# A change to a kernel

A Trainium2 kernel in raw Bass. Each change is traced through the code before it is run; then its result is given, and at the end why.

## The inputs

The reference program's inputs, by name, type and shape:

~~~text
dense_ctx: float32 [512, 16]
ids: int32 [512, 32]
tbl_0: float32 [1250, 32]
tbl_1: float32 [12500, 32]
tbl_2: float32 [125000, 32]
tbl_3: float32 [12500, 32]
tbl_4: float32 [125000, 32]
tbl_5: float32 [12500, 32]
tbl_6: float32 [12500, 32]
tbl_7: float32 [1000, 32]
tbl_8: float32 [1000, 32]
tbl_9: float32 [12500, 32]
tbl_10: float32 [1000, 32]
tbl_11: float32 [125000, 32]
tbl_12: float32 [125000, 32]
tbl_13: float32 [12500, 32]
tbl_14: float32 [125000, 32]
tbl_15: float32 [125000, 32]
tbl_16: float32 [1000, 32]
tbl_17: float32 [1000, 32]
tbl_18: float32 [12500, 32]
tbl_19: float32 [1000, 32]
tbl_20: float32 [125000, 32]
tbl_21: float32 [1250, 32]
tbl_22: float32 [1000, 32]
tbl_23: float32 [1000, 32]
tbl_24: float32 [1250, 32]
tbl_25: float32 [1250, 32]
tbl_26: float32 [1250, 32]
tbl_27: float32 [1250, 32]
tbl_28: float32 [1000, 32]
tbl_29: float32 [1250, 32]
tbl_30: float32 [1250, 32]
tbl_31: float32 [1000, 32]
W_top1: float32 [272, 512]
b_top1: float32 [512]
W_top2: float32 [512, 256]
b_top2: float32 [256]
W_top3: float32 [256, 1]
L0_rec_filter_0: float32 [1, 1024, 128]
L0_rec_filter_1: float32 [1, 4096, 128]
~~~

## The kernel

This version passes the check below.

~~~python
from contextlib import ExitStack
import numpy as np
import concourse.bass as bass
from concourse import mybir
BATCH, FIELDS, DIM, MAPS = 512, 32, 32, 128
DENSE, HID1, HID2 = 16, 512, 256
P = 128
TILES = BATCH // P
D_GROUP = 4
GROUPS_TILE = DIM // D_GROUP
GROUPS = TILES * GROUPS_TILE
CHUNKS = GROUPS * D_GROUP
SHIFTS = FIELDS // 2
TAIL = FIELDS // 2
KQ = SHIFTS * FIELDS // P
BANK = 512
H_BANK = BANK // MAPS
HQ = FIELDS // H_BANK
TAIL_ROWS = 4 * TAIL
ACT_BANKS = (0, 2, 4, 6)
DVE_BANKS = tuple(hq for hq in range(HQ) if hq not in ACT_BANKS)
ACT_C, DVE_C = len(ACT_BANKS), len(DVE_BANKS)
ACT_N, DVE_N = D_GROUP * ACT_C, D_GROUP * DVE_C
ACT_RING, DVE_RING, PROD_RING = 2, 4, 2 * ACT_C
STT_N = DVE_N * H_BANK
SUM_N = 2 * D_GROUP
assert ACT_C == 4 and ACT_N % ACT_RING == 0 and DVE_N % DVE_RING == 0 and ACT_N % PROD_RING == 0
TURN_AT = (2, 7)
EVACUATE_AT = (3, 0)
PAIRS_AT = {(0, 3): 0, (0, 5): 1, (0, 7): 2, (1, 3): 3}
LOADS = 2 * (P // FIELDS)
L1_AT = {(1, 1): 0, (1, 5): 1, (2, 1): 2, (2, 5): 3, (2, 7): 4}
HIGH_AT, LOW_AT = (3, 0), (3, 1)
BLOCKS = 4
F_BLOCK = FIELDS // BLOCKS
GATHER_CHUNKS = 22
EARLY = slice(0, TILES - 1)
LATE = slice(TILES - 1, TILES)
def mlp_part(tiles):
    return 0 if tiles == EARLY else 1
def cin_tower(nc, dense, ids, tables, w_top1, b_top1, w_top2, b_top2, w_top3, w0_a, w0_b, w1, out):
    f32, f32r, i32 = mybir.dt.float32, mybir.dt.float32r, mybir.dt.int32
    ALU, ACT = mybir.AluOpType, mybir.ActivationFunctionType
    with ExitStack() as ctx:
        def sb(name, shape, dt=f32):
            return ctx.enter_context(nc.sbuf_tensor("sb_" + name, shape, dt))
        def sem(name):
            return ctx.enter_context(nc.semaphore(name))
        ids_sb = sb("ids", [P, TILES, FIELDS], i32)
        ids_next = sb("ids_next", [P, FIELDS], i32)
        rows_next = sb("rows_next", [P, FIELDS, DIM])
        emb = sb("emb", [P, DIM, FIELDS])
        xs = sb("xs", [P, 2, D_GROUP, FIELDS])
        tail_raw = sb("tail_raw", [P, D_GROUP, TAIL])
        tails = sb("tails", [P, 2, D_GROUP * TAIL_ROWS], f32r)
        tails_t = sb("tails_t", [P, 2 * P], f32r)
        x_rows = sb("x_rows", [P, 2, P])
        x_t = sb("x_t", [P, P])
        x_own = sb("x_own", [P, D_GROUP * P])
        pairs = sb("pairs", [P, KQ, D_GROUP * P])
        w0m = sb("w0m", [P, KQ, MAPS])
        w0m_b = sb("w0m_b", [P, KQ, MAPS])
        w0t = sb("w0t", [P, MAPS])
        w0t_b = sb("w0t_b", [P, MAPS])
        w0t_hi = sb("w0t_hi", [P, MAPS], f32r)
        w0t_r = sb("w0t_r", [P, 2, MAPS], f32r)
        ident = sb("ident", [P, P])
        ident_r = sb("ident_r", [P, P], f32r)
        c1_hi = sb("c1_hi", [P, 2, D_GROUP * P], f32r)
        c1_lo = sb("c1_lo", [P, 2, D_GROUP * P], f32r)
        w1_raw = sb("w1_raw", [P, FIELDS, MAPS])
        w1_hi = sb("w1_hi", [P, FIELDS * MAPS], f32r)
        w1_lo = sb("w1_lo", [P, FIELDS * MAPS], f32r)
        prod = sb("prod", [P, PROD_RING, BANK])
        gpair = sb("gpair", [P, 2 * BANK])
        gsum = sb("gsum", [P, D_GROUP, BANK])
        gfold = sb("gfold", [P, D_GROUP, BANK // 2])
        acc = sb("acc", [P, 2, D_GROUP, 2 * MAPS])
        c2 = sb("c2", [P, D_GROUP, MAPS])
        s1 = sb("s1", [P, TILES, D_GROUP * P])
        s2 = sb("s2", [P, TILES, D_GROUP * MAPS])
        wt1 = sb("wt1", [P, 2, HID1])
        wt1_d = sb("wt1_d", [DENSE, HID1])
        wt2 = sb("wt2", [P, HID1 // P, HID2])
        wt3 = sb("wt3", [P, HID2 // P])
        bt1 = sb("bt1", [P, HID1 // P])
        bt2 = sb("bt2", [P, HID2 // P])
        dense_sb = sb("dense", [P, TILES, DENSE])
        dense_t = sb("dense_t", [DENSE, BATCH])
        f1 = sb("f1", [P, BATCH])
        f2b = sb("f2b", [P, TILES, MAPS])
        f2 = sb("f2", [P, BATCH])
        s_half = sb("s_half", [P, 2, TILES, 2 * P])
        h1 = sb("h1", [P, HID1 // P, BATCH])
        h2 = sb("h2", [P, HID2 // P, BATCH])
        y_sb = sb("y", [1, BATCH])
        banks = [ctx.enter_context(nc.psum_tensor(f"bank{i}", [P, BANK], f32)) for i in range(8)]
        ps_turn, ps_c1 = banks[0], banks[1]
        ps_act, ps_dve = banks[2:2 + ACT_RING], banks[2 + ACT_RING:]
        ids_in, w0_in, w1_in, mlp_in = map(sem, ("ids_in", "w0_in", "w1_in", "mlp_in"))
        sums_zeroed = sem("sums_zeroed")
        ids_staged, emb_first, emb_ready, settled = map(sem, ("ids_staged", "emb_first", "emb_ready", "settled"))
        gathered = [sem(f"gathered_{i}") for i in range(BLOCKS)]
        ident_steps, ident_ready, w0_steps, w1_hi_ready, w1_lo_ready = map(sem, ("ident_steps", "ident_ready", "w0_steps", "w1_hi_ready", "w1_lo_ready"))
        xs_ready, row_steps, pairs_ready, tail_used = map(sem, ("xs_ready", "row_steps", "pairs_ready", "tail_used"))
        turned, evacuated, l1_done = map(sem, ("turned", "evacuated", "l1_done"))
        written, spread, sp_settled = map(sem, ("written", "spread", "sp_settled"))
        hi_ready, lo_ready, c1_free = map(sem, ("hi_ready", "lo_ready", "c1_free"))
        act_full, dve_full, products, stt_done = map(sem, ("act_full", "dve_full", "products", "stt_done"))
        sums, folded, final_steps = map(sem, ("sums", "folded", "final_steps"))
        mlp_fold, mlp_turned, mlp_copied = map(sem, ("mlp_fold", "mlp_turned", "mlp_copied"))
        h1_full, h1_ready, h2_full, h2_ready = map(sem, ("h1_full", "h1_ready", "h2_full", "h2_ready"))
        y_full, y_ready, stored = map(sem, ("y_full", "y_ready", "stored"))
        ROW_STEPS = 4
        W0_DMAS, MLP_DMAS = 4, 7
        turned_x = nc.dram_tensor("turned_x", (2, 2 * FIELDS, D_GROUP * P), f32).ap()
        block = ctx.enter_context(nc.Block())
        @block.sync
        def _(sp):
            sp.dma_start(ids_sb[:, :, :], ids.rearrange("(t p) f -> p t f", p=P)).then_inc(ids_in, 16)
            sp.dma_start(w1_raw[:, :, :], w1.rearrange("(h m) n -> m h n", m=MAPS)).then_inc(w1_in, 16)
            sp.dma_start(wt1[:, :, :], w_top1[0:2 * P, :].rearrange("(k p) n -> p k n", p=P)).then_inc(mlp_in, 16)
            sp.dma_start(wt1_d[:, :], w_top1[2 * P:2 * P + DENSE, :]).then_inc(mlp_in, 16)
            sp.dma_start(wt2[:, :, :], w_top2.rearrange("(k p) n -> p k n", p=P)).then_inc(mlp_in, 16)
            sp.dma_start(wt3[:, :], w_top3.rearrange("(k p) o -> p (k o)", p=P),
                         allow_slow_non_contiguous=True).then_inc(mlp_in, 16)
            sp.dma_start(bt1[:, :], b_top1.rearrange("(k p) -> p k", p=P),
                         allow_slow_non_contiguous=True).then_inc(mlp_in, 16)
            sp.dma_start(bt2[:, :], b_top2.rearrange("(k p) -> p k", p=P),
                         allow_slow_non_contiguous=True).then_inc(mlp_in, 16)
            sp.dma_start(dense_sb[:, :, :], dense.rearrange("(t p) f -> p t f", p=P)).then_inc(mlp_in, 16)
            def spread_rows(n, parity):
                slot, row = turned_x[parity], D_GROUP * P
                if not isinstance(n, int) or n >= 2:
                    sp.wait_ge(spread, 16 * LOADS * (n - 1))
                    sp.sem_inc(sp_settled, 1)
                sp.wait_ge(evacuated, 2 * n + 1)
                sp.sem_inc(sp_settled, 1)
                for half in range(2):
                    dst = bass.AP(slot.tensor, slot.offset + half * FIELDS * row, [[P, D_GROUP], [row, FIELDS], [1, P]])
                    sp.dma_start(dst, x_t[:, :]).then_inc(written, 16)
                sp.wait_ge(written, 32 * (n + 1))
                sp.sem_inc(sp_settled, 1)
                if not isinstance(n, int) or n >= 1:
                    sp.wait_ge(pairs_ready, KQ * n)
                    sp.sem_inc(sp_settled, 1)
                for a in range(P // FIELDS):
                    sp.dma_start(x_own[a * FIELDS:(a + 1) * FIELDS, :], slot[0:FIELDS, :]).then_inc(spread, 16)
                if not isinstance(n, int) or n >= 1:
                    sp.wait_ge(l1_done, n)
                    sp.sem_inc(sp_settled, 1)
                for a in range(P // FIELDS):
                    src = bass.AP(slot.tensor, slot.offset + a * row, [[row, FIELDS], [P // FIELDS * row, KQ], [1, row]])
                    sp.dma_start(pairs[a * FIELDS:(a + 1) * FIELDS, :, :], src).then_inc(spread, 16)
            spread_rows(0, 0)
            spread_rows(1, 1)
            with sp.Fori(1, GROUPS // 2) as i:
                spread_rows(2 * i, 0)
                spread_rows(2 * i + 1, 1)
            sp.wait_ge(y_ready, 2)
            sp.dma_start(out.rearrange("b o -> o b"), y_sb[:, :]).then_inc(stored, 16)
            sp.wait_ge(stored, 16)
        @block.gpsimd
        def _(pool):
            def wait(semaphore, value):
                if not isinstance(value, int) or value > 0:
                    pool.wait_ge(semaphore, value)
            def settle():
                pool.sem_inc(settled, 1)
            def gather(src_ids, f):
                nc.gpsimd.indirect_dma_start(
                    out=rows_next[:, f, :], out_offset=None, in_=tables[f],
                    in_offset=bass.IndirectOffsetOnAxis(ap=src_ids, axis=0)).then_inc(gathered[f // F_BLOCK], 16)
            def switch_tile(t):
                for block_sem in gathered:
                    pool.wait_ge(block_sem, 16 * F_BLOCK * (t + 1))
                pool.wait_ge(xs_ready, GROUPS_TILE * t)
                pool.wait_ge(row_steps, ROW_STEPS * GROUPS_TILE * t)
                settle()
                nc.gpsimd.tensor_copy(emb[:, :, :], rows_next[:, :, :].rearrange("p f d -> p d f")).then_inc(emb_ready, 1)
                pool.wait_ge(emb_ready, t)
                settle()
            def stage_rows(n, parity, d0):
                x = emb[:, d0:d0 + D_GROUP, :]
                twice = lambda ap: ap.unsqueeze(2).to_broadcast([P, D_GROUP, 2, TAIL])
                x_a, x_b = twice(x[:, :, 0:TAIL]), twice(x[:, :, TAIL:2 * TAIL])
                slots = tails[:, parity, :].rearrange("p (d a s h) -> p d a s h", d=D_GROUP, a=2, s=2)
                wait(row_steps, ROW_STEPS * n)
                settle()
                nc.gpsimd.tensor_copy(x_rows[:, parity, :].rearrange("p (d f) -> p d f", d=D_GROUP), x).then_inc(row_steps, 1)
                nc.gpsimd.tensor_tensor(out=tail_raw[:, :, :], in0=x[:, :, 0:TAIL], in1=x[:, :, TAIL:2 * TAIL],
                                        op=ALU.mult).then_inc(row_steps, 1)
                nc.gpsimd.tensor_tensor(out=slots[:, :, :, 0, :], in0=x_a, in1=x_b, op=ALU.mult).then_inc(row_steps, 1)
                pool.wait_ge(row_steps, ROW_STEPS * n + 3)
                nc.gpsimd.tensor_tensor(out=slots[:, :, :, 1, :], in0=twice(tail_raw[:, :, :]),
                                        in1=slots[:, :, :, 0, :].bitcast(f32), op=ALU.subtract).then_inc(row_steps, 1)
            def stage_scalars(d0, parity):
                nc.gpsimd.tensor_copy(xs[:, parity, :, :], emb[:, d0:d0 + D_GROUP, 0:FIELDS]).then_inc(xs_ready, 1)
            def add_products(g, c):
                wait(sums, SUM_N * g + 2 * c)
                if c == 0:
                    wait(folded, g)
                pool.wait_ge(products, ACT_N * g + ACT_C * (c + 1))
                both = prod[:, (c % 2) * ACT_C:(c % 2 + 1) * ACT_C, :].rearrange("p k n -> p (k n)")
                nc.gpsimd.tensor_tensor(out=gpair[:, :], in0=both[:, 0:2 * BANK], in1=both[:, 2 * BANK:4 * BANK],
                                        op=ALU.add).then_inc(sums, 1)
                pool.wait_ge(sums, SUM_N * g + 2 * c + 1)
                nc.gpsimd.tensor_tensor(out=gsum[:, c, :], in0=gpair[:, 0:BANK], in1=gpair[:, BANK:2 * BANK],
                                        op=ALU.add).then_inc(sums, 1)
            def fold(g):
                pool.wait_ge(sums, SUM_N * (g + 1))
                wait(final_steps, 3 * g)
                nc.gpsimd.tensor_tensor(out=gfold[:, :, :], in0=gsum[:, :, 0:BANK // 2], in1=gsum[:, :, BANK // 2:BANK],
                                        op=ALU.add).then_inc(folded, 1)
            nc.gpsimd.memset(ident[:, :], 0.0).then_inc(ident_steps, 1)
            pool.wait_ge(ident_steps, 1)
            nc.gpsimd.affine_select(out=ident[:, :], in_=ident[:, :], compare_op=ALU.not_equal, fill=1.0, base=0,
                                    pattern=[[-1, P]], channel_multiplier=1).then_inc(ident_steps, 1)
            pool.wait_ge(ids_in, 16)
            for f in range(FIELDS):
                gather(ids_sb[:, 0, f:f + 1], f)
            pool.wait_ge(emb_first, BLOCKS)
            stage_rows(0, 0, 0)
            stage_scalars(0, 0)
            stage_rows(1, 1, D_GROUP)
            def batch_tile(t, last):
                for j in range(GROUPS_TILE):
                    g = GROUPS_TILE * t + j
                    for c in range(D_GROUP):
                        q = D_GROUP * j + c
                        if not last:
                            if q == 0:
                                nc.gpsimd.tensor_copy(ids_next[:, :], ids_sb[:, t + 1, :]).then_inc(ids_staged, 1)
                                pool.wait_ge(ids_staged, t + 1)
                                settle()
                            if q < GATHER_CHUNKS:
                                for f in range(q * FIELDS // GATHER_CHUNKS, (q + 1) * FIELDS // GATHER_CHUNKS):
                                    gather(ids_next[:, f:f + 1], f)
                        if c == 1 and not (last and j == GROUPS_TILE - 1):
                            wait(products, ACT_N * g)
                            wait(stt_done, STT_N * g)
                            settle()
                            stage_scalars(D_GROUP * ((j + 1) % GROUPS_TILE), (j + 1) % 2)
                        if c == 1 and not (last and j >= GROUPS_TILE - 2):
                            if j == GROUPS_TILE - 2:
                                switch_tile(t + 1)
                            pool.wait_ge(turned, g + 1)
                            stage_rows(g + 2, j % 2, D_GROUP * ((j + 2) % GROUPS_TILE))
                        add_products(g, c)
                    fold(g)
            batch_tile(0, False)
            with pool.Fori(1, TILES - 1) as t:
                batch_tile(t, False)
            batch_tile(TILES - 1, True)
        @block.tensor
        def _(pe):
            def turn(n, parity):
                pe.wait_ge(row_steps, ROW_STEPS * (n + 1))
                if not isinstance(n, int) or n >= 1:
                    pe.wait_ge(evacuated, 2 * n)
                nc.tensor.transpose(ps_turn[:, 0:P], x_rows[:, parity, :], ident[:, :])
                for j in range(2):
                    last = nc.tensor.transpose(ps_turn[:, (j + 1) * P:(j + 2) * P].bitcast(f32r),
                                               tails[:, parity, j * P:(j + 1) * P], ident_r[:, :])
                last.then_inc(turned, 1)
            def layer1(n, step):
                if step == 0:
                    pe.wait_ge(evacuated, 2 * n + 2)
                    if not isinstance(n, int) or n >= 1:
                        pe.wait_ge(c1_free, n)
                    by_parity = ps_c1[:, :].rearrange("p (j s b) -> p s j b", s=2, b=P)
                    for s in range(2):
                        last = nc.tensor.matmul(by_parity[:, s], w0t_r[:, s, :], tails_t[:, :], start=s == 0, stop=False)
                    last.then_inc(tail_used, 1)
                else:
                    kq = step - 1
                    pe.wait_ge(pairs_ready, KQ * n + step)
                    last = nc.tensor.matmul(ps_c1[:, :], w0m[:, kq, :], pairs[:, kq, :], start=False, stop=step == KQ)
                    if step == KQ:
                        last.then_inc(l1_done, 1)
            def group(g, parity, first=False, before_last=False, last=False):
                pe.wait_ge(hi_ready, g + 1)
                pe.wait_ge(lo_ready, g + 1)
                for c in range(D_GROUP):
                    hi, lo = (x[:, parity, c * P:(c + 1) * P] for x in (c1_hi, c1_lo))
                    for hq in range(HQ):
                        if last and (c, hq) == (3, 0):
                            turn_features(EARLY)
                        if (c, hq) == TURN_AT and not (last or before_last):
                            turn(g + 2, parity)
                        if not last:
                            if (c, hq) in L1_AT:
                                layer1(g + 1, L1_AT[c, hq])
                        if hq in ACT_BANKS:
                            k = ACT_C * c + ACT_BANKS.index(hq)
                            if not (first and k < ACT_RING):
                                pe.wait_ge(products, ACT_N * g + k + 1 - ACT_RING)
                            bank, full = ps_act[k % ACT_RING], act_full
                        else:
                            k = DVE_C * c + DVE_BANKS.index(hq)
                            if not (first and k < DVE_RING):
                                pe.wait_ge(stt_done, STT_N * g + H_BANK * (k + 1 - DVE_RING))
                            bank, full = ps_dve[k % DVE_RING], dve_full
                        cols = slice(hq * BANK, (hq + 1) * BANK)
                        nc.tensor.matmul(bank[:, :], hi, w1_hi[:, cols], start=True, stop=False)
                        nc.tensor.matmul(bank[:, :], hi, w1_lo[:, cols], start=False, stop=False)
                        nc.tensor.matmul(bank[:, :], lo, w1_hi[:, cols], start=False, stop=True).then_inc(full, 1)
            def turn_features(tiles):
                part = mlp_part(tiles)
                if part == 0:
                    pe.wait_ge(mlp_in, 16 * MLP_DMAS)
                else:
                    pe.wait_ge(h2_ready, HID2 // P)
                for i, t in enumerate(range(tiles.start, tiles.stop)):
                    last = nc.tensor.transpose(ps_turn[0:DENSE, i * P:(i + 1) * P], dense_sb[:, t, :], ident[:, :])
                last.then_inc(mlp_turned, 1)
                pe.wait_ge(mlp_fold, 4 * (part + 1))
                for i, t in enumerate(range(tiles.start, tiles.stop)):
                    last = nc.tensor.transpose(ps_c1[:, i * P:(i + 1) * P], f2b[:, t, :], ident[:, :])
                last.then_inc(mlp_turned, 1)
            def mlp(tiles):
                part, cols = mlp_part(tiles), slice(tiles.start * P, tiles.stop * P)
                n = cols.stop - cols.start
                pe.wait_ge(mlp_copied, 2 * (part + 1))
                for m in range(HID1 // P):
                    if m == 2:
                        pe.wait_ge(products, ACT_N * GROUPS)
                    if m == 2 and part:
                        pe.wait_ge(y_ready, part)
                    maps, bank = slice(m * P, (m + 1) * P), banks[m]
                    nc.tensor.matmul(bank[:, 0:n], wt1[:, 0, maps], f1[:, cols], start=True, stop=False)
                    nc.tensor.matmul(bank[:, 0:n], wt1[:, 1, maps], f2[:, cols], start=False, stop=False)
                    nc.tensor.matmul(bank[:, 0:n], wt1_d[:, maps], dense_t[:, cols], start=False, stop=True).then_inc(h1_full, 1)
                for m in range(HID2 // P):
                    for k in range(HID1 // P):
                        if m == 0:
                            pe.wait_ge(h1_ready, HID1 // P * part + max(k, 1) + 1)
                        last = nc.tensor.matmul(banks[m][:, 0:n], wt2[:, k, m * P:(m + 1) * P], h1[:, k, cols],
                                                start=k == 0, stop=k == HID1 // P - 1)
                    last.then_inc(h2_full, 1)
                for k in range(HID2 // P):
                    pe.wait_ge(h2_ready, HID2 // P * part + k + 1)
                    last = nc.tensor.matmul(banks[2][0:1, 0:n], wt3[:, k:k + 1], h2[:, k, cols], start=k == 0, stop=k == HID2 // P - 1)
                last.then_inc(y_full, 1)
            pe.wait_ge(ident_steps, 2)
            pe.wait_ge(ident_ready, 1)
            turn(0, 0)
            turn(1, 1)
            pe.wait_ge(w0_steps, 7)
            for step in range(KQ + 1):
                layer1(0, step)
            pe.wait_ge(w1_hi_ready, 1)
            pe.wait_ge(w1_lo_ready, 1)
            group(0, 0, first=True)
            with pe.Fori(0, (GROUPS - 2) // 2 - 1) as i:
                group(2 * i + 1, 1)
                group(2 * i + 2, 0)
            group(GROUPS - 3, 1)
            group(GROUPS - 2, 0, before_last=True)
            group(GROUPS - 1, 1, last=True)
            mlp(EARLY)
            turn_features(LATE)
            mlp(LATE)
        @block.scalar
        def _(act):
            for src, dst in (w0_a, w0m), (w0_b, w0m_b):
                act.dma_start(dst[:, :, :], src[0:KQ * P, :].rearrange("(k p) n -> p k n", p=P)).then_inc(w0_in, 16)
            for src, dst in (w0_a, w0t), (w0_b, w0t_b):
                repeated = bass.AP(src.tensor, src.offset + KQ * P * MAPS, [[0, P // TAIL], [MAPS, TAIL], [1, MAPS]])
                act.dma_start(dst[:, :], repeated).then_inc(w0_in, 16)
            act.wait_ge(w1_in, 16)
            nc.scalar.activation(w1_hi[:, :], w1_raw[:, :, :].rearrange("p h n -> p (h n)"), ACT.Copy).then_inc(w1_hi_ready, 1)
            def evacuate(n):
                later = not isinstance(n, int) or n >= 1
                act.wait_ge(turned, n + 1)
                if later:
                    act.wait_ge(written, 32 * n)
                nc.scalar.activation(x_t[:, :], ps_turn[:, 0:P], ACT.Copy).then_inc(evacuated, 1)
                if later:
                    act.wait_ge(tail_used, n)
                nc.scalar.activation(tails_t[:, :], ps_turn[:, P:3 * P], ACT.Copy).then_inc(evacuated, 1)
            def high_part(n, parity):
                act.wait_ge(l1_done, n + 1)
                nc.scalar.activation(c1_hi[:, parity, :], ps_c1[:, :], ACT.Relu).then_inc(hi_ready, 1)
            def group(g, parity, first=False, before_last=False, last=False):
                act.wait_ge(xs_ready, g + 1)
                for c in range(D_GROUP):
                    for hq in range(HQ):
                        if (c, hq) == EVACUATE_AT and not (last or before_last):
                            evacuate(g + 2)
                        if not last:
                            if (c, hq) == HIGH_AT:
                                high_part(g + 1, 1 - parity)
                        if hq not in ACT_BANKS:
                            continue
                        i = ACT_BANKS.index(hq)
                        k = ACT_C * c + i
                        if i == 0 and (c >= 2 or not first):
                            act.wait_ge(sums, SUM_N * g + 2 * (c - 2) + 1)
                        act.wait_ge(act_full, ACT_N * g + k + 1)
                        for j in range(H_BANK):
                            h = hq * H_BANK + j
                            cols = slice(j * MAPS, (j + 1) * MAPS)
                            last_product = nc.scalar.activation(prod[:, k % PROD_RING, cols], ps_act[k % ACT_RING][:, cols],
                                                                ACT.Copy, scale=xs[:, parity, c, h:h + 1])
                        last_product.then_inc(products, 1)
            def copy_features(tiles):
                part, cols = mlp_part(tiles), slice(tiles.start * P, tiles.stop * P)
                n = cols.stop - cols.start
                act.wait_ge(mlp_turned, 2 * part + 1)
                nc.scalar.activation(dense_t[:, cols], ps_turn[0:DENSE, 0:n], ACT.Copy).then_inc(mlp_copied, 1)
                act.wait_ge(mlp_turned, 2 * part + 2)
                nc.scalar.activation(f2[:, cols], ps_c1[:, 0:n], ACT.Copy).then_inc(mlp_copied, 1)
            evacuate(0)
            high_part(0, 0)
            evacuate(1)
            group(0, 0, first=True)
            with act.Fori(0, (GROUPS - 2) // 2 - 1) as i:
                group(2 * i + 1, 1)
                group(2 * i + 2, 0)
            group(GROUPS - 3, 1)
            group(GROUPS - 2, 0, before_last=True)
            group(GROUPS - 1, 1, last=True)
            copy_features(EARLY)
            for tiles in (EARLY, LATE):
                part, cols = mlp_part(tiles), slice(tiles.start * P, tiles.stop * P)
                n = cols.stop - cols.start
                if part:
                    copy_features(tiles)
                for m in range(HID1 // P):
                    act.wait_ge(h1_full, HID1 // P * part + m + 1)
                    nc.scalar.activation(h1[:, m, cols], banks[m][:, 0:n], ACT.Relu, bias=bt1[:, m:m + 1]).then_inc(h1_ready, 1)
                for m in range(HID2 // P):
                    act.wait_ge(h2_full, HID2 // P * part + m + 1)
                    nc.scalar.activation(h2[:, m, cols], banks[m][:, 0:n], ACT.Relu, bias=bt2[:, m:m + 1]).then_inc(h2_ready, 1)
                act.wait_ge(y_full, part + 1)
                nc.scalar.activation(y_sb[:, cols], banks[2][0:1, 0:n], ACT.Copy).then_inc(y_ready, 1)
        @block.vector
        def _(dve):
            nc.vector.memset(s1[:, :, :], 0.0).then_inc(sums_zeroed, 1)
            nc.vector.memset(s2[:, :, :], 0.0).then_inc(sums_zeroed, 1)
            dve.wait_ge(ident_steps, 2)
            nc.vector.tensor_copy(ident_r[:, :], ident[:, :]).then_inc(ident_ready, 1)
            dve.wait_ge(w0_in, 16 * W0_DMAS)
            nc.vector.memset(w0m_b[0:FIELDS, 0, :], 0.0).then_inc(w0_steps, 1)
            nc.vector.tensor_tensor(out=w0t[:, :], in0=w0t[:, :], in1=w0t_b[:, :], op=ALU.add).then_inc(w0_steps, 1)
            dve.wait_ge(w0_steps, 2)
            nc.vector.tensor_tensor(out=w0m[:, :, :], in0=w0m[:, :, :], in1=w0m_b[:, :, :], op=ALU.add)
            nc.vector.tensor_copy(w0t_hi[:, :], w0t[:, :])
            dve.wait_ge(sums_zeroed, 1)
            nc.vector.tensor_copy(w0t_r[:, :, :].rearrange("p s m -> p (s m)"), s1[:, 0, 0:2 * MAPS]).then_inc(w0_steps, 1)
            dve.wait_ge(w0_steps, 3)
            for s in range(2):
                rows = slice(s * TAIL_ROWS, (s + 1) * TAIL_ROWS)
                nc.vector.tensor_copy(w0t_r[rows, s, :], w0t[rows, :]).then_inc(w0_steps, 1)
            dve.wait_ge(w0_steps, 5)
            for s in range(2):
                rows = slice(s * TAIL_ROWS + TAIL_ROWS // 2, (s + 1) * TAIL_ROWS)
                nc.vector.tensor_tensor(out=w0t_r[rows, s, :], in0=w0t[rows, :], in1=w0t_hi[rows, :].bitcast(f32),
                                        op=ALU.subtract).then_inc(w0_steps, 1)
            dve.wait_ge(w1_hi_ready, 1)
            nc.vector.tensor_tensor(out=w1_lo[:, :], in0=w1_raw[:, :, :].rearrange("p h n -> p (h n)"),
                                    in1=w1_hi[:, :].bitcast(f32), op=ALU.subtract).then_inc(w1_lo_ready, 1)
            for i in range(BLOCKS):
                fields = slice(i * F_BLOCK, (i + 1) * F_BLOCK)
                dve.wait_ge(gathered[i], 16 * F_BLOCK)
                nc.vector.tensor_copy(emb[:, :, fields], rows_next[:, fields, :].rearrange("p f d -> p d f")).then_inc(emb_first, 1)
            def make_pairs(n, kq):
                if kq == 0:
                    dve.wait_ge(spread, 16 * LOADS * (n + 1))
                nc.vector.tensor_tensor(out=pairs[:, kq, :], in0=pairs[:, kq, :], in1=x_own[:, :],
                                        op=ALU.mult).then_inc(pairs_ready, 1)
            def low_part(n, parity, tile):
                dve.wait_ge(hi_ready, n + 1)
                nc.vector.scalar_tensor_tensor(out=c1_lo[:, parity, :], in0=ps_c1[:, :], scalar=0.0,
                                               in1=c1_hi[:, parity, :].bitcast(f32), op0=ALU.max,
                                               op1=ALU.subtract).then_inc(lo_ready, 1)
                dve.wait_ge(c1_free, n)
                nc.vector.scalar_tensor_tensor(out=s1[:, tile, :], in0=ps_c1[:, :], scalar=0.0, in1=s1[:, tile, :],
                                               op0=ALU.max, op1=ALU.add).then_inc(c1_free, 1)
            def finish(n, parity, tile, step):
                if step == 0:
                    dve.wait_ge(folded, n + 1)
                    nc.vector.tensor_tensor(out=acc[:, parity, :, :], in0=acc[:, parity, :, :], in1=gfold[:, :, :],
                                            op=ALU.add).then_inc(final_steps, 1)
                elif step == 1:
                    dve.wait_ge(final_steps, 3 * n + 1)
                    nc.vector.tensor_tensor(out=c2[:, :, :], in0=acc[:, parity, :, 0:MAPS],
                                            in1=acc[:, parity, :, MAPS:2 * MAPS], op=ALU.add).then_inc(final_steps, 1)
                else:
                    dve.wait_ge(final_steps, 3 * n + 2)
                    nc.vector.scalar_tensor_tensor(out=s2[:, tile, :], in0=c2[:, :, :].rearrange("p d n -> p (d n)"),
                                                   scalar=0.0, in1=s2[:, tile, :], op0=ALU.max,
                                                   op1=ALU.add).then_inc(final_steps, 1)
            def group(g, parity, tile_next, tile_before, first=False, last=False):
                dve.wait_ge(xs_ready, g + 1)
                for c in range(D_GROUP):
                    if c == D_GROUP - 1 and not first:
                        dve.wait_ge(final_steps, 3 * g)
                    i = 0
                    for hq in range(HQ):
                        if (c, hq) in PAIRS_AT and not last:
                            make_pairs(g + 1, PAIRS_AT[c, hq])
                        if (c, hq) == LOW_AT and not last:
                            low_part(g + 1, 1 - parity, tile_next)
                        if last and (c, hq) == (2, 0):
                            fold_features(EARLY)
                        if hq in ACT_BANKS:
                            continue
                        k = DVE_C * c + DVE_BANKS.index(hq)
                        if c == 1 and not first and k > DVE_C:
                            finish(g - 1, 1 - parity, tile_before, k - DVE_C - 1)
                        dve.wait_ge(dve_full, DVE_N * g + k + 1)
                        bank = ps_dve[k % DVE_RING]
                        for j in range(H_BANK):
                            h = hq * H_BANK + j
                            half = acc[:, parity, c, (i % 2) * MAPS:(i % 2 + 1) * MAPS]
                            source = bank[:, j * MAPS:(j + 1) * MAPS]
                            x_h = xs[:, parity, c, h:h + 1]
                            if i < 2:
                                ins = nc.vector.tensor_scalar(half, source, x_h, None, ALU.mult)
                            else:
                                dve.wait_ge(stt_done, STT_N * g + H_BANK * k + j - 1)
                                ins = nc.vector.scalar_tensor_tensor(out=half, in0=source, scalar=x_h, in1=half,
                                                                     op0=ALU.mult, op1=ALU.add)
                            ins.then_inc(stt_done, 1)
                            i += 1
            def fold_features(tiles):
                part = mlp_part(tiles)
                f1_t = f1[:, :].rearrange("p (t b) -> p t b", t=TILES)
                for m, (src, dst) in enumerate(((s2, f2b[:, tiles, :]), (s1, f1_t[:, tiles, :]))):
                    nc.vector.tensor_tensor(out=s_half[:, m, tiles, :], in0=src[:, tiles, 0:2 * P],
                                            in1=src[:, tiles, 2 * P:4 * P], op=ALU.add).then_inc(mlp_fold, 1)
                    dve.wait_ge(mlp_fold, 4 * part + 2 * m + 1)
                    nc.vector.tensor_tensor(out=dst, in0=s_half[:, m, tiles, 0:P], in1=s_half[:, m, tiles, P:2 * P],
                                            op=ALU.add).then_inc(mlp_fold, 1)
            dve.wait_ge(sums_zeroed, 2)
            for kq in range(KQ):
                make_pairs(0, kq)
            low_part(0, 0, 0)
            group(0, 0, 0, 0, first=True)
            with dve.Fori(0, (GROUPS - 2) // 2) as i:
                group(2 * i + 1, 1, (i + 1) // 4, i // 4)
                group(2 * i + 2, 0, (2 * i + 3) // 8, (2 * i + 1) // 8)
            group(GROUPS - 1, 1, None, TILES - 1, last=True)
            dve.wait_ge(stt_done, STT_N * GROUPS)
            for step in range(3):
                finish(GROUPS - 1, 1, TILES - 1, step)
            dve.wait_ge(final_steps, 3 * GROUPS)
            fold_features(LATE)
def kernel(**inputs):
    import concourse.bacc as bacc
    from concourse.bass_utils import run_bass_kernel_spmd
    nc = bacc.Bacc("TRN2", target_bir_lowering=False, num_devices=1)
    h, k = np.arange(FIELDS)[None, :], np.arange(SHIFTS + 1)[:, None]
    other = (h + k) % FIELDS
    rows_a = (h * FIELDS + other).reshape(-1)[:SHIFTS * FIELDS + TAIL]
    rows_b = (other * FIELDS + h).reshape(-1)[:SHIFTS * FIELDS + TAIL]
    filter_0 = np.asarray(inputs["L0_rec_filter_0"])[0]
    arrays = {"dense_ctx": inputs["dense_ctx"], "ids": inputs["ids"]}
    arrays |= {f"tbl_{f}": inputs[f"tbl_{f}"] for f in range(FIELDS)}
    arrays |= {name: inputs[name] for name in ("W_top1", "b_top1", "W_top2", "b_top2", "W_top3")}
    arrays |= {"w0_a": filter_0[rows_a], "w0_b": filter_0[rows_b],
               "w1": np.asarray(inputs["L0_rec_filter_1"])[0]}
    arrays = {name: np.ascontiguousarray(a) for name, a in arrays.items()}
    ap = {name: nc.dram_tensor(name, a.shape, mybir.dt.from_np(a.dtype), kind="ExternalInput").ap()
          for name, a in arrays.items()}
    y = nc.dram_tensor("y", (BATCH, 1), mybir.dt.float32, kind="ExternalOutput").ap()
    cin_tower(nc, ap["dense_ctx"], ap["ids"], [ap[f"tbl_{f}"] for f in range(FIELDS)], ap["W_top1"], ap["b_top1"],
              ap["W_top2"], ap["b_top2"], ap["W_top3"], ap["w0_a"], ap["w0_b"], ap["w1"], y)
    r = run_bass_kernel_spmd(nc, [arrays], core_ids=[0])
    return r.results[0]["y"]
~~~

## The check

Each version is built for the chip and then run in the instruction-level simulator with its race detector on. The run must end, and the outputs must be finite and agree with the reference within bounds. A version can fail by a data race, a semaphore race, a deadlock, NaN or inf, wrong values, a read of memory that it has not written, or a refusal by the build. The simulator fills memory that was never written with NaN and refuses most reads of bytes that still belong to an earlier tile.

## Change 1, to the kernel above

~~~diff
--- before.py
+++ after.py
@@ -28,7 +28,6 @@
 TURN_AT = (2, 7)
 EVACUATE_AT = (3, 0)
 PAIRS_AT = {(0, 3): 0, (0, 5): 1, (0, 7): 2, (1, 3): 3}
-LOADS = 2 * (P // FIELDS)
 L1_AT = {(1, 1): 0, (1, 5): 1, (2, 1): 2, (2, 5): 3, (2, 7): 4}
 HIGH_AT, LOW_AT = (3, 0), (3, 1)
 BLOCKS = 4
@@ -104,7 +103,8 @@
         ident_steps, ident_ready, w0_steps, w1_hi_ready, w1_lo_ready = map(sem, ("ident_steps", "ident_ready", "w0_steps", "w1_hi_ready", "w1_lo_ready"))
         xs_ready, row_steps, pairs_ready, tail_used = map(sem, ("xs_ready", "row_steps", "pairs_ready", "tail_used"))
         turned, evacuated, l1_done = map(sem, ("turned", "evacuated", "l1_done"))
-        written, spread, sp_settled = map(sem, ("written", "spread", "sp_settled"))
+        written, own_spread, sp_settled = map(sem, ("written", "own_spread", "sp_settled"))
+        spread = [sem(f"spread_{kq}") for kq in range(KQ)]
         hi_ready, lo_ready, c1_free = map(sem, ("hi_ready", "lo_ready", "c1_free"))
         act_full, dve_full, products, stt_done = map(sem, ("act_full", "dve_full", "products", "stt_done"))
         sums, folded, final_steps = map(sem, ("sums", "folded", "final_steps"))
@@ -132,8 +132,9 @@
             def spread_rows(n, parity):
                 slot, row = turned_x[parity], D_GROUP * P
                 if not isinstance(n, int) or n >= 2:
-                    sp.wait_ge(spread, 16 * LOADS * (n - 1))
-                    sp.sem_inc(sp_settled, 1)
+                    for loaded in (own_spread, *spread):
+                        sp.wait_ge(loaded, 16 * (n - 1))
+                        sp.sem_inc(sp_settled, 1)
                 sp.wait_ge(evacuated, 2 * n + 1)
                 sp.sem_inc(sp_settled, 1)
                 for half in range(2):
@@ -144,14 +145,14 @@
                 if not isinstance(n, int) or n >= 1:
                     sp.wait_ge(pairs_ready, KQ * n)
                     sp.sem_inc(sp_settled, 1)
-                for a in range(P // FIELDS):
-                    sp.dma_start(x_own[a * FIELDS:(a + 1) * FIELDS, :], slot[0:FIELDS, :]).then_inc(spread, 16)
+                own = bass.AP(slot.tensor, slot.offset, [[0, P // FIELDS], [row, FIELDS], [1, row]])
+                sp.dma_start(x_own[:, :], own).then_inc(own_spread, 16)
                 if not isinstance(n, int) or n >= 1:
                     sp.wait_ge(l1_done, n)
                     sp.sem_inc(sp_settled, 1)
-                for a in range(P // FIELDS):
-                    src = bass.AP(slot.tensor, slot.offset + a * row, [[row, FIELDS], [P // FIELDS * row, KQ], [1, row]])
-                    sp.dma_start(pairs[a * FIELDS:(a + 1) * FIELDS, :, :], src).then_inc(spread, 16)
+                for kq in range(KQ):
+                    src = bass.AP(slot.tensor, slot.offset + kq * P // FIELDS * row, [[row, P // FIELDS], [row, FIELDS], [1, row]])
+                    sp.dma_start(pairs[:, kq, :], src).then_inc(spread[kq], 16)
             spread_rows(0, 0)
             spread_rows(1, 1)
             with sp.Fori(1, GROUPS // 2) as i:
@@ -244,7 +245,7 @@
                         if c == 1 and not (last and j >= GROUPS_TILE - 2):
                             if j == GROUPS_TILE - 2:
                                 switch_tile(t + 1)
-                            pool.wait_ge(turned, g + 1)
+                            pool.wait_ge(turned, 2 * g + 2)
                             stage_rows(g + 2, j % 2, D_GROUP * ((j + 2) % GROUPS_TILE))
                         add_products(g, c)
                     fold(g)
@@ -254,13 +255,14 @@
             batch_tile(TILES - 1, True)
         @block.tensor
         def _(pe):
-            def turn(n, parity):
-                pe.wait_ge(row_steps, ROW_STEPS * (n + 1))
+            def turn(n, parity, bank=ps_turn):
+                pe.wait_ge(row_steps, ROW_STEPS * n + 1)
                 if not isinstance(n, int) or n >= 1:
                     pe.wait_ge(evacuated, 2 * n)
-                nc.tensor.transpose(ps_turn[:, 0:P], x_rows[:, parity, :], ident[:, :])
+                nc.tensor.transpose(ps_turn[:, 0:P], x_rows[:, parity, :], ident[:, :]).then_inc(turned, 1)
+                pe.wait_ge(row_steps, ROW_STEPS * (n + 1))
                 for j in range(2):
-                    last = nc.tensor.transpose(ps_turn[:, (j + 1) * P:(j + 2) * P].bitcast(f32r),
+                    last = nc.tensor.transpose(bank[:, (j + 1) * P:(j + 2) * P].bitcast(f32r),
                                                tails[:, parity, j * P:(j + 1) * P], ident_r[:, :])
                 last.then_inc(turned, 1)
             def layer1(n, step):
@@ -344,7 +346,7 @@
                 last.then_inc(y_full, 1)
             pe.wait_ge(ident_steps, 2)
             pe.wait_ge(ident_ready, 1)
-            turn(0, 0)
+            turn(0, 0, ps_act[0])
             turn(1, 1)
             pe.wait_ge(w0_steps, 7)
             for step in range(KQ + 1):
@@ -370,15 +372,17 @@
                 act.dma_start(dst[:, :], repeated).then_inc(w0_in, 16)
             act.wait_ge(w1_in, 16)
             nc.scalar.activation(w1_hi[:, :], w1_raw[:, :, :].rearrange("p h n -> p (h n)"), ACT.Copy).then_inc(w1_hi_ready, 1)
-            def evacuate(n):
+            def evacuate(n, bank=ps_turn):
                 later = not isinstance(n, int) or n >= 1
-                act.wait_ge(turned, n + 1)
+                act.wait_ge(turned, 2 * n + (2 if bank is ps_turn else 1))
                 if later:
                     act.wait_ge(written, 32 * n)
                 nc.scalar.activation(x_t[:, :], ps_turn[:, 0:P], ACT.Copy).then_inc(evacuated, 1)
+                if bank is not ps_turn:
+                    act.wait_ge(turned, 2 * n + 2)
                 if later:
                     act.wait_ge(tail_used, n)
-                nc.scalar.activation(tails_t[:, :], ps_turn[:, P:3 * P], ACT.Copy).then_inc(evacuated, 1)
+                nc.scalar.activation(tails_t[:, :], bank[:, P:3 * P], ACT.Copy).then_inc(evacuated, 1)
             def high_part(n, parity):
                 act.wait_ge(l1_done, n + 1)
                 nc.scalar.activation(c1_hi[:, parity, :], ps_c1[:, :], ACT.Relu).then_inc(hi_ready, 1)
@@ -411,7 +415,7 @@
                 nc.scalar.activation(dense_t[:, cols], ps_turn[0:DENSE, 0:n], ACT.Copy).then_inc(mlp_copied, 1)
                 act.wait_ge(mlp_turned, 2 * part + 2)
                 nc.scalar.activation(f2[:, cols], ps_c1[:, 0:n], ACT.Copy).then_inc(mlp_copied, 1)
-            evacuate(0)
+            evacuate(0, ps_act[0])
             high_part(0, 0)
             evacuate(1)
             group(0, 0, first=True)
@@ -467,7 +471,8 @@
                 nc.vector.tensor_copy(emb[:, :, fields], rows_next[:, fields, :].rearrange("p f d -> p d f")).then_inc(emb_first, 1)
             def make_pairs(n, kq):
                 if kq == 0:
-                    dve.wait_ge(spread, 16 * LOADS * (n + 1))
+                    dve.wait_ge(own_spread, 16 * (n + 1))
+                dve.wait_ge(spread[kq], 16 * (n + 1))
                 nc.vector.tensor_tensor(out=pairs[:, kq, :], in0=pairs[:, kq, :], in1=x_own[:, :],
                                         op=ALU.mult).then_inc(pairs_ready, 1)
             def low_part(n, parity, tile):
~~~

### Trace

1. The hunks, in order.
 - `LOADS` is deleted (it was 8).
 - Semaphore `spread` becomes `own_spread` plus a list `spread[0..3]`.
 - The slot-reuse wait in `spread_rows` now covers five semaphores, against `16 * (n - 1)`, each followed by `sp_settled`.
 - Four `x_own` loads become one DMA with a step-0 source, and four `pairs` loads become one per `kq`.
 - Pool waits `turned` at `2 * g + 2`.
 - `turn` waits `row_steps` at `4n + 1`, increments `turned` twice, and takes a `bank` for the tail transposes. `turn(0, 0, ps_act[0])` uses `banks[2]`.
 - `evacuate` takes the same bank and doubled counts.
 - `make_pairs` waits on `own_spread` and then on `spread[kq]`.

2. Names. `LOADS` stood in two places, the slot wait and `make_pairs`, and both are rewritten. The bare `spread` is now always indexed or unpacked. Four semaphores are added to a set of some sixty, and the Trainium skill gives 256 per NeuronCore. No name is left dangling.

3. Do the new loads put the same rows in the same partitions? `P // FIELDS` = 4, `row` = 512, KQ = 4. The old source for partition `a*32+f`, column kq, was row `a + f + 4*kq`. The new one starts at `kq * P // FIELDS * row`, which is kq*128//32*512 = 4*kq*512, and walks `[[row, 4], [row, 32], [1, row]]`, giving row `4*kq + a + f`. For kq=3 the last row is 12+3+31 = 46, below the slot's 64.
 For `x_own`, partition `a*32+f` gets row f, as before. Both destinations have 128 partitions of 512 elements; the sources have 4 x 32 x 512. The kept `w0t` load has the same form, a `[[0, 8], [MAPS, 16], [1, MAPS]]` source into `[128, 128]`. A repeated source is legal. The partition step stays in dim 0 of the SBUF side. The data are identical.

4. Can a DMA wait be met by a mix of two transfers on one semaphore? Each transfer adds 16.
 - `own_spread`, n=0: DVE waits 16. The load for n=1 is issued after `pairs_ready >= 4`, which is after DVE passed that wait and used all four blocks. Middle n=7: the wait is 128, and load 8 is issued after `pairs_ready >= 32`. Last n=31: the wait is 512 and no load follows.
 - `spread[kq]`: load n+1 is issued after `l1_done >= n + 1`, and layer1 of n waited `pairs_ready >= 4n + 4`. Load n had therefore landed and been waited on.
 At most one transfer per semaphore is in flight, so the full count identifies it, as the Trainium skill's DMA page demands.

5. Slot reuse in DRAM. At n=2 SP waits all five at 16, so every load of group 0 has landed before slot 0 is rewritten. At n=31 the waits are 480, which covers groups 0 to 29; group 30 uses the other slot. The loads of n follow `written >= 32(n+1)`. SP takes the waits in order, and none depends on a later SP instruction: `spread` for n-2 was issued two calls earlier.

6. SBUF reuse. `x_own` is overwritten for n after `pairs_ready >= 4n`, so all four multiplies of n-1 have completed. `pairs` is overwritten after `l1_done >= n`, so the matmuls that read it are done. `make_pairs(n, kq)` reads `x_own` behind the kq=0 wait on the same queue, and its own block behind `spread[kq]`. Blocks not yet landed are untouched by that multiply. This closes.

7. Does `row_steps >= 4n + 1` prove that `x_rows` is written? Before stage n the value is 4n, and `wait(row_steps, ROW_STEPS * n)` holds Pool until then. Three Pool instructions then increment without waits between them: the `x_rows` copy, `tail_raw`, and the first slots product. The question is whether a later one can increment first. The Trainium skill's GPSIMD page says a core may start N+1 while others finish N, but each core takes instructions in order and an instruction completes only when all eight are done. So N+1 cannot complete before N, and 4n+1 belongs to the copy. PE reads `tails` only after `4(n+1)`, when the subtraction has completed. For n=0 the values are 1 and 4; for n=31 they are 125 and 128.

8. The `turned` counts. `turn(n)` takes the value from 2n to 2n+1 and then 2n+2; the PE page says MATMULs complete in program order. Pool, before `stage_rows(g + 2)`, rewrites `x_rows` and `tails` of g's parity and needs both increments of `turn(g)`: 2g+2. With g=0 that is 2; with g=29 it is 60. A count of 2g+1 would have allowed `tails` to be overwritten early; the diff uses the larger one. `evacuate(n)` in the default bank waits 2n+2. No other line waits on `turned`.

9. PSUM bank conflict: in the usual case PE writes `ps_turn` twice with a `row_steps` wait between. Could ACT read the bank meanwhile? `evacuate(n)` waits 2n+2, after the last transpose, and the next turn waits `evacuated >= 2n + 2`, after both copies. No overlap.
 For n=0, ACT reads `banks[0]` at `turned >= 1` while PE may write tails into `banks[2]`. The banks differ, so there is no collision. ACT then waits `turned >= 2` before reading `banks[2]` columns 128:384, all written by the two transposes. `turn(1, 1)` goes to `banks[0]` after `evacuated >= 2`, which is past both reads.

10. Who writes `ps_act[0]` next? `group(0, first=True)` skips the `products` wait for k<2, so nothing in that branch guards the bank. PE program order does: `turn(1, 1)` waits `evacuated >= 2`, and `layer1(0, 0)` waits it again. The tail copy is therefore complete before the first group matmul, whose `start=True` overwrites. DVE does not touch that bank until later phases.

11. Deadlock at start-up. PE waits `row_steps` 1, then 4, with Pool needing nothing from PE until group 0. ACT waits 1, then 2. SP waits `evacuated >= 1`, which the first copy gives even before the tails arrive. `stage_rows(1)` needs only `row_steps` 4. DVE's `make_pairs(0, kq)` needs only SP's loads, and layer1 then needs `pairs_ready` and `w0_steps`. No cycle. In the loop, the first transpose's earlier start adds no dependency; the second wait is the old one.

12. Operands: `bank[:, ...].bitcast(f32r)` is a full PSUM tensor of 512 fp32 like `ps_turn`; ACT may read PSUM; the default `bank=ps_turn` makes `bank is ps_turn` exact identity. All legal.

13. Weighing. No fault followed from any step. The riskiest new access is the tail transpose into `ps_act[0]`, a bank whose first group matmuls carry no `products` wait; `pe.wait_ge(evacuated, 2 * n + 2)` in `layer1(0, 0)` closes it. The second riskiest is the early read of `x_rows`, closed by Pool's completion order. The forecast is a pass, with a small residue for the build's treatment of the three-dimensional sources.

Verdict before the run: it passes the check (chance of passing: 90 in 100).

### Result

The version passed the check.

## Why change 1 passed

A near version failed with a data race:

~~~text
PsumBankConflict: PSUM bank conflict (core 0): PE WRITE(bank0) and the earlier Activation READ(bank0) both use PSUM bank 0, partitions 0-31, and nothing orders them: the earlier instruction is Activation instruction #6 and engine PE is only synchronized with Activation instructions through #5.
Prior Instruction I-2850 : ACT Activation wait:S[turned]>=1 out=[dt.float32@sb_x_t_set:[[128, 128], [1, 128]]] in=[dt.float32@bank0_set:[[512, 128], [1, 128]], 0, 1, 0] func=ActivationFunctionType.Copy  update:S[evacuated]++1
[cut]
~~~

From that version to this one (the hunks that bear on the fault; one other is left out):

~~~diff
--- before.py
+++ after.py
@@ -256,5 +256,5 @@
         @block.tensor
         def _(pe):
-            def turn(n, parity):
+            def turn(n, parity, bank=ps_turn):
                 pe.wait_ge(row_steps, ROW_STEPS * n + 1)
                 if not isinstance(n, int) or n >= 1:
@@ -263,5 +263,5 @@
                 pe.wait_ge(row_steps, ROW_STEPS * (n + 1))
                 for j in range(2):
-                    last = nc.tensor.transpose(ps_turn[:, (j + 1) * P:(j + 2) * P].bitcast(f32r),
+                    last = nc.tensor.transpose(bank[:, (j + 1) * P:(j + 2) * P].bitcast(f32r),
                                                tails[:, parity, j * P:(j + 1) * P], ident_r[:, :])
                 last.then_inc(turned, 1)
@@ -347,5 +347,5 @@
             pe.wait_ge(ident_steps, 2)
             pe.wait_ge(ident_ready, 1)
-            turn(0, 0)
+            turn(0, 0, ps_act[0])
             turn(1, 1)
             pe.wait_ge(w0_steps, 7)
@@ -373,14 +373,15 @@
             act.wait_ge(w1_in, 16)
             nc.scalar.activation(w1_hi[:, :], w1_raw[:, :, :].rearrange("p h n -> p (h n)"), ACT.Copy).then_inc(w1_hi_ready, 1)
-            def evacuate(n):
+            def evacuate(n, bank=ps_turn):
                 later = not isinstance(n, int) or n >= 1
-                act.wait_ge(turned, 2 * n + 1)
+                act.wait_ge(turned, 2 * n + (2 if bank is ps_turn else 1))
                 if later:
                     act.wait_ge(written, 32 * n)
                 nc.scalar.activation(x_t[:, :], ps_turn[:, 0:P], ACT.Copy).then_inc(evacuated, 1)
-                act.wait_ge(turned, 2 * n + 2)
+                if bank is not ps_turn:
+                    act.wait_ge(turned, 2 * n + 2)
                 if later:
                     act.wait_ge(tail_used, n)
-                nc.scalar.activation(tails_t[:, :], ps_turn[:, P:3 * P], ACT.Copy).then_inc(evacuated, 1)
+                nc.scalar.activation(tails_t[:, :], bank[:, P:3 * P], ACT.Copy).then_inc(evacuated, 1)
             def high_part(n, parity):
                 act.wait_ge(l1_done, n + 1)
~~~

The place most easily broken is PSUM bank 0 during the split first turn. `turn(0, ...)` now increments `turned` after the `x_rows` transpose, and `evacuate(0, ps_act[0])` starts its `x_t` copy from `ps_turn` at `turned >= 1`, while PE may still be issuing the two tail transposes. What keeps this right is `turn(0, 0, ps_act[0])`: the tails go to `bank[:, (j + 1) * P:(j + 2) * P]`, which is bank 2, so ACT reads bank 0 while PE writes another bank.

Every later turn keeps its tails in `ps_turn`, but there `act.wait_ge(turned, 2 * n + (2 if bank is ps_turn else 1))` holds ACT until both increments have come.

The near version had neither: tails in `ps_turn` and `act.wait_ge(turned, 2 * n + 1)`. Its message shows that: an Activation with `wait:S[turned]>=1` reading bank0 into `sb_x_t`, and a PE write to bank0 that nothing orders. That the PE write is the first tail transpose is likely; the printed part does not name it. The columns differ (0 to 127 against 128 to 383), so the deciding rule is the PSUM page's: two engines may not use one bank and quadrant at once, whatever the address. The message states the same rule.

The trace in hindsight. The forecast was right. Step 9 decided it: it set ACT's read of `banks[0]` at `turned >= 1` against tail writes into `banks[2]`, and showed that later turns wait 2n+2. Step 10 closed the borrowed bank through `evacuated >= 2`.

Step 8 is false in "No other line waits on `turned`": `evacuate(0, ps_act[0])` waits on it at 1 and then at 2, as step 9 itself says. Step 2's "some sixty" semaphores is a miscount: the code declares 48, and 52 after the change, still below the 256 on the core, of which some are reserved. Step 10's "until later phases" is wrong too: DVE reads only `ps_c1` and `ps_dve` (banks 1 and 4 to 7) and never touches bank 2.

Step 4's "At most one transfer per semaphore is in flight" holds: load n+1 follows `pairs_ready` or `l1_done` of n.

The pass settles the doubt left in step 13 about the build's treatment of the three-dimensional sources. Step 7's order of Pool completions passed the simulator; on a chip it is not run.

To carry over. When a completion count on PSUM writes is split so that a reader can start earlier, check that the writes still to come go to another bank or quadrant than the one being read, or are ordered after the read; disjoint columns of one bank and quadrant do not suffice.
